# A change to a kernel

A Trainium2 kernel in raw Bass. Each change is traced through the code before it is run; then its result is given, and at the end why.

## The inputs

The reference program's inputs, by name, type and shape:

~~~text
L0_attn_x: float32 [8, 256, 256]
L0_attn_Wq: float32 [256, 256]
L0_attn_bq: float32 [256]
L0_attn_Wk: float32 [64, 256]
L0_attn_bk: float32 [64]
L0_attn_Wv: float32 [64, 256]
L0_attn_bv: float32 [64]
L0_attn_Wo: float32 [256, 256]
L0_attn_bo: float32 [256]
L0_attn_q_gain: float32 [16]
L0_ffn_router_w: float32 [8, 256]
L0_ffn_gate_w: float32 [8, 512, 256]
L0_ffn_up_w: float32 [8, 512, 256]
L0_ffn_down_w: float32 [8, 256, 512]
~~~

## The kernel

This version passes the check below. Parts that the changes do not touch are left out, as marked.

~~~python
from contextlib import ExitStack
import numpy as np
import concourse.bass as bass
from concourse import mybir
F32, F16, BF16 = (mybir.dt.float32, mybir.dt.float16, mybir.dt.bfloat16)
I32 = mybir.dt.int32
ALU, ACT, AX = (mybir.AluOpType, mybir.ActivationFunctionType, mybir.AxisListType)
P = 128
B, S, D = (8, 256, 256)
H, KVH = (16, 4)
HD = D // H
E, I = (8, 512)
# ... lines 13 to 16 left out
BT = 4
BLK = BT * P
KD = D // P
KI = I // P
QKVW = D + 2 * KVH * HD
QK = H + KVH
G = H // KVH
# ... lines 24 to 31 left out
RANGES = {'pre': (3, 3), 'fp': (4, 31), 'wp': (3, 7), 'ff': (4, 35), 'ap': (8, 23), 'qk': (9, 24), 'a3': (10, 25), 'hd': (12, 27), 'pw': (13, 28), 'os': (14, 29), 'op': (15, 30), 'st': (24, 35)}
CUTS = sorted({n for a, b in RANGES.values() for n in (a, b + 1) if n >= 4} | {5, 7})
RUNS = list(zip(CUTS, CUTS[1:]))
def active(n):
    return {f for f, (a, b) in RANGES.items() if a <= n <= b}
class Lane:
    def __init__(self, sem, stage, labels, extra=0):
        self.sem, self.labels = (sem, labels)
# ... lines 40 to 44 left out
    def at(self, n, label):
        return (self.sem, self.value(n, label))
def build(nc, d):
    with ExitStack() as ctx:
        def sb(name, shape, dt):
            return ctx.enter_context(nc.sbuf_tensor(name, shape, dt))
        def sem(name):
            return ctx.enter_context(nc.semaphore(name))
        X = sb('X', [P, NT, D], F32)
        W = sb('W', [P, E, 2, 3, W3], F16)
        room = sb('room', [P, 3 * W3], F32)
# ... lines 56 to 62 stand in the diff
        def part(*shape):
            nonlocal used
            size = int(np.prod(shape))
# ... lines 66 to 73 left out
        HS = sb('HS', [P, 2, 2, KI, BLK], F16)
# ... lines 75 to 85 left out
        RW = sb('RW', [P, KD, E], F32)
        WQKV = sb('WQKV', [P, KD, QKVW], F32)
        WO = sb('WO', [P, KD, D], F32)
# ... lines 89 to 95 left out
        NSIN = sb('NSIN', [P, 2, HD // 2], F32)
        ident = sb('ident', [P, P], F32)
        ident16 = sb('ident16', [P, P], F16)
# ... lines 99 to 105 stand in the diff
        EC = sb('EC', [P, 1], F32)
        PR = sb('PR', [P, E], F32)
        EQ = sb('EQ', [P, E, E], F32)
# ... lines 109 to 121 stand in the diff
        VS = sb('VS', [P, 3, 2, KVH, VW], BF16)
        QT = sb('QT', [P, 2, 2, H // 2, P], F16)
        KT = sb('KT', [P, 2, KVH, 2, 2, P], F16)
        MX = sb('MX', [P, 2, G], F32)
        NB = sb('NB', [P, 2, G], F32)
# ... lines 127 to 129 left out
        OS = sb('OS', [P, D], F32)
        OT = sb('OT', [P, KD, P], F32)
        GB = [ctx.enter_context(nc.psum_tensor(f'G{i}', [P, BLK], F32)) for i in range(2)]
        UB = [ctx.enter_context(nc.psum_tensor(f'U{i}', [P, BLK], F32)) for i in range(2)]
        YB = ctx.enter_context(nc.psum_tensor('YB', [P, BLK], F32))
        BA, BB, BC = (ctx.enter_context(nc.psum_tensor(f'B{c}', [P, BLK], F32)) for c in 'ABC')
# ... lines 136 to 138 left out
        s_w = [sem(f's_w{j}') for j in range(3)]
        s_early = [sem(f's_early{j}') for j in range(3)]
        s_i1, s_i2 = (sem('s_i1'), sem('s_i2'))
# ... lines 142 to 156 stand in the diff
        def steps(eng, body):
            for a, b in RUNS:
                if b - a == 1:
                    body(a, active(a))
# ... lines 161 to 169 left out
        def had(n, act):
            return active(n - 1) if isinstance(n, int) else act
        def pe_gu(eng, n, act, i):
# ... lines 173 to 185 left out
            for j, bank in ((0, GB[i % 2]), (1, UB[i % 2])):
# ... lines 187 to 189 left out
                for k in range(KD):
                    for wl, xl in ((0, 0), (0, 1), (1, 0)):
                        if new and wl == 1 and (k == 0):
                            eng.wait_ge(*L['v_wp'].at(n if h else n - 1, f'lo.{j}.{1 - h}'))
                        mm = eng.matmul(bank[:, :], W[:, e, wl, j, k * I + m * P:k * I + (m + 1) * P], XS16[:, xpar(n), xl, k, :, :].rearrange('p a b -> p (a b)'), start=q == 0, stop=q == 3 * KD - 1)
                        q += 1
            mm.then_inc(L['p_gu'].sem, 1)
        def y_bank(act, i):
            return YB if i % 2 == 0 or act & {'hd', 'pw'} else BC
        def pe_y(eng, n, act, i, bank=None, ks=range(KI)):
# ... lines 200 to 202 left out
            bank = bank or y_bank(act, i)
# ... lines 204 to 213 left out
            for k in ks:
                for hl, wl in ((0, 0), (0, 1), (1, 0)):
                    if m == 0 and wl == 0:
                        eng.wait_ge(*L['g_ff' if hl else 'a_ff'].at(n if h else n - 1, f"{('lo' if hl else 'hi')}{KI * par + k}"))
                    mm = eng.matmul(bank[:, 0:D], HS[:, par, hl, k, m * P:(m + 1) * P], W[:, e, wl, 2, k * D:(k + 1) * D], start=k + hl + wl == 0, stop=k == KI - 1 and hl == 1)
            if ks[-1] == KI - 1:
                mm.then_inc(L['p_y'].sem, 1)
        def pe_tp(eng, lane, ready, n, k_, bank, c):
            eng.wait_ge(*L[ready].at(n, 'xn'))
            for k in range(KD):
                mm = eng.transpose(bank[:, c + k * P:c + (k + 1) * P], LN[k_][4][:, k * P:(k + 1) * P], ident[:, :])
            mm.then_inc(L[lane].sem, 1)
        def pe_lg(eng, n, bank):
            eng.wait_ge(*L['a_xt'].at(n, 'xt'))
            for k in range(KD):
# ... lines 229 to 246 stand in the diff
            eng.wait_ge(*L['v_a3'].at(n, 'klo1'))
            eng.wait_ge(*L['a_a3'].at(n, 'khi1'))
            qs = QS[:, :, :, :].rearrange('p h s c -> p (h s c)')
            ks = KS[:, :, :, :, :].rearrange('p h u s c -> p (h u s c)')
            a16, b16 = (BA[:, :].bitcast(F16), BB[:, :].bitcast(F16))
            for j in range(H // 2):
                mm = eng.transpose(a16[:, j * P:(j + 1) * P], qs[:, j * P:(j + 1) * P], ident16[:, :])
            mm.then_inc(L['p_a3'].sem, 1)
            for j in range(KVH):
                mm = eng.transpose(b16[:, j * P:(j + 1) * P], ks[:, j * P:(j + 1) * P], ident16[:, :])
            mm.then_inc(L['p_a3'].sem, 1)
        def pe_scores(eng, n, act, it):
            par, kv = ((n - 12) // 2 % 2, 2 * (n % 2) + it)
            if it == 0:
                eng.wait_ge(*L['a_a3'].at(n - 1 if 'a3' in act else 25, 'qe'))
                eng.wait_ge(*L['v_a3'].at(n - 1 if 'a3' in act else 25, 'ke1'))
            if it == 0:
# ... lines 264 to 274 stand in the diff
            mm.then_inc(L['p_hd'].sem, 1)
            if it == 0:
# ... lines 277 to 318 stand in the diff
                    o = BC[:, (qt * G + g) * VW:(qt * G + g + 1) * VW]
# ... lines 320 to 333 stand in the diff
                mm = eng.transpose(BB[:, k * P:(k + 1) * P], OS[:, k * P:(k + 1) * P], ident[:, :])
            mm.then_inc(L['p_op'].sem, 1)
# ... lines 336 to 342 stand in the diff
            for k in range(KD):
                mm = eng.matmul(BB[:, D:2 * D], OT[:, k, :], WO[:, k, :], start=k == 0, stop=k == KD - 1)
            mm.then_inc(L['p_op'].sem, 1)
        def pe_body(eng, n, act):
            for p in range(16):
# ... lines 348 to 350 left out
                elif not (isinstance(n, int) and n == 4 and (i < 4)):
                    pe_y(eng, n, act, i)
                if p == 0 and isinstance(n, int) and (n == RANGES['qk'][0]):
                    eng.wait_ge(s_aw, 16 * 11)
                if p == 0 and 'qk' in act:
# ... lines 356 to 363 stand in the diff
                    if 'hd' in act:
                        eng.wait_ge(*L['a_hd'].at(n, 'e0.3'))
# ... lines 366 to 385 stand in the diff
                    if 'hd' in act:
                        eng.wait_ge(*L['a_hd'].at(n, 'e1.3'))
                    elif 'a3' in act:
                        eng.wait_ge(*L['a_a3'].at(n, 'qe'))
                    elif 'ap' in act:
                        eng.wait_ge(*L['a_ap'].at(n, 'xt'))
# ... lines 392 to 399 stand in the diff
            eng.wait_ge(*L['v_ff'].at(n - 1 if i < 2 else n, f'h{(i - 2) % 8}'))
            apart(eng, n - 1 if i < 2 else n)
            eng.activation(TS[:, i % 2, :], GB[i % 2][:, :], ACT.Tanh, scale=TSC[:, e, :]).then_inc(L['a_ff'].sem, 1)
# ... lines 403 to 407 left out
            eng.activation(HS[:, h, 0, m, :], H32[:, i % 2, :], ACT.Copy).then_inc(L['a_ff'].sem, 1)
# ... lines 409 to 418 left out
            eng.activation(EX[:, :], bank[:, 0:E], ACT.Exp, bias=NM[:, 0:1], accum_out=ES[:, 0:1]).then_inc(L['a_rt'].sem, 1)
        def act_wp(eng, n, x, js):
# ... lines 421 to 424 left out
            for j in js:
                eng.activation(W[:, e, 0, j, :], raw[:, j, :], ACT.Copy, scale=SCW[:, j:j + 1]).then_inc(L['a_wp'].sem, 1)
                if j == 2:
                    eng.activation(raw[:, j, :], raw[:, j, :], ACT.Copy, scale=SCW[:, j:j + 1]).then_inc(L['a_wp'].sem, 1)
# ... lines 429 to 435 stand in the diff
                    s, p = (BA[:, g * P:(g + 1) * P], P32[:, 0, g, :])
                else:
                    s = (BB, BC)[g // 2][:, g % 2 * 2 * P:(g % 2 + 1) * 2 * P].rearrange('p (a b) -> p a b', a=2)
# ... lines 439 to 448 stand in the diff
                eng.wait_ge(*L['p_qk'].at(n, 'qkv'))
            eng.activation(LN['a'][5][:, :, :].rearrange('p a b -> p (a b)'), BA[:, D:2 * D], ACT.Copy).then_inc(L['a_ap'].sem, 1)
        def act_a3_hi(eng, n):
            eng.wait_ge(*L['v_a3'].at(n, 'r'))
            eng.wait_ge(*L['p_a3'].at(n - 1, 'kt'))
            q = RA[:, 0:H * HD].rearrange('p (h c) -> p h c', c=HD)
            k = RA[:, H * HD:].rearrange('p (h c) -> p h c', c=HD)
            eng.activation(QS[:, :, 0:4:2, :], q.unsqueeze(2).broadcast_to([P, H, 2, HD]), ACT.Copy).then_inc(L['a_a3'].sem, 1)
            for s in range(2):
                eng.activation(KS[:, :, :, s, :], k.unsqueeze(2).broadcast_to([P, KVH, 2, HD]), ACT.Copy).then_inc(L['a_a3'].sem, 1)
# ... lines 459 to 461 left out
            eng.activation(QT[:, (n - 10) // 2 % 2, n % 2, :, :].rearrange('p a b -> p (a b)'), BA[:, :].bitcast(F16), ACT.Copy).then_inc(L['a_a3'].sem, 1)
# ... lines 463 to 465 left out
            eng.activation(OT[:, :, :].rearrange('p a b -> p (a b)'), BB[:, 0:D], ACT.Copy).then_inc(L['a_op'].sem, 1)
# ... lines 467 to 473 left out
                    eng.activation(EX4[:, :, :], LG4[:, :, :], ACT.Exp).then_inc(L['a_pre'].sem, 1)
# ... lines 475 to 504 left out
            eng.scalar_tensor_tensor(TS[:, i % 2, :], TS[:, i % 2, :], 1.0, GB[i % 2][:, :], ALU.add, ALU.mult).then_inc(L['v_ff'].sem, 1)
# ... lines 506 to 510 left out
            eng.scalar_tensor_tensor(H32[:, i % 2, :], TS[:, i % 2, :], H_C, UB[i % 2][:, :], ALU.mult, ALU.mult).then_inc(L['v_ff'].sem, 1)
# ... lines 512 to 519 left out
            eng.tensor_tensor(WTC[:, h, :], WT[:, blk(n), :, e], CF[:, e, :].broadcast_to([P, BT]), ALU.mult).then_inc(L['v_wc'].sem, 1)
        def dve_y(eng, n, act, i, bank=None):
# ... lines 522 to 527 left out
            eng.scalar_tensor_tensor(x, (bank or y_bank(act, i))[:, 0:D], WTC[:, 1 - h, m:m + 1], x, ALU.mult, ALU.add).then_inc(L['v_y'].sem, 1)
        def dve_ln(eng, n, lane, k, t):
            ST, MV, VE, _, _, _ = LN[k]
# ... lines 531 to 536 left out
        def dve_xn(eng, n, lane, glane, k, t, free):
            _, MV, _, RS, XN, _ = LN[k]
# ... lines 539 to 541 left out
        def dve_split(eng, n):
            XT = LN['f'][5]
# ... lines 544 to 547 left out
            eng.tensor_scalar(XS16[:, par, 0, :, c, :], XT[:, :, :], XS, None, ALU.mult).then_inc(L['v_sp'].sem, 1)
            eng.wait_ge(*L['v_sp'].at(n, 'xh'))
            eng.scalar_tensor_tensor(XS16[:, par, 1, :, c, :], XT[:, :, :], XS, XS16[:, par, 0, :, c, :], ALU.mult, ALU.subtract).then_inc(L['v_sp'].sem, 1)
        def dve_rt1(eng, n, bank):
            eng.wait_ge(*L['p_lg'].at(n, 'lg'))
            eng.tensor_reduce(NM[:, :], bank[:, 0:E], AX.X, ALU.max, negate=True).then_inc(L['v_rt'].sem, 1)
        def dve_rt2(eng, n):
            eng.wait_ge(*L['a_rt'].at(n, 'ex'))
            eng.reciprocal(EC[:, :], ES[:, :]).then_inc(L['v_rt'].sem, 1)
            eng.wait_ge(*L['v_rt'].at(n, 'rc'))
            eng.tensor_scalar(PR[:, :], EX[:, :], EC[:, 0:1], None, ALU.mult).then_inc(L['v_rt'].sem, 1)
# ... lines 559 to 561 left out
            eng.tensor_tensor(EQ[:, :, :], pf, pe, ALU.is_equal).then_inc(L['v_rt'].sem, 1)
            eng.tensor_tensor(GT[:, :, :], pf, pe, ALU.is_gt).then_inc(L['v_rt'].sem, 1)
        def dve_rt3(eng, n):
            eng.wait_ge(*L['g_rt'].at(n, 'bp'))
            eng.tensor_reduce(CUM[:, :], EQ[:, :, :], AX.X, ALU.add).then_inc(L['v_rt'].sem, 1)
            eng.wait_ge(*L['v_rt'].at(n, 'cum'))
            eng.scalar_tensor_tensor(WT[:, n // BT % (NT // BT), n % BT, :], CUM[:, :], TOP_P, PR[:, :], ALU.is_le, ALU.mult).then_inc(L['v_rt'].sem, 1)
# ... lines 569 to 576 left out
                eng.tensor_reduce(MXW[:, j:j + 1], raw[:, j, :], AX.X, ALU.max, apply_absolute_value=True).then_inc(L['v_wp'].sem, 1)
# ... lines 578 to 580 left out
            eng.tensor_scalar(MAW[:, :], MAW[:, :], 1e-30, None, ALU.max).then_inc(L['v_wp'].sem, 1)
            eng.wait_ge(*L['v_wp'].at(n, f'cl{x}'))
            eng.tensor_scalar(PEW[:, :].bitcast(I32), MAW[:, :].bitcast(I32), 2139095040, None, ALU.bitwise_and).then_inc(L['v_wp'].sem, 1)
            eng.wait_ge(*L['v_wp'].at(n, f'pe{x}'))
            eng.reciprocal(SCW[:, :], PEW[:, :]).then_inc(L['v_wp'].sem, 1)
            eng.wait_ge(*L['v_wp'].at(n, f'rc{x}'))
            eng.tensor_scalar(SCW[:, :], SCW[:, :], 2.0 ** WTOP, None, ALU.mult).then_inc(L['v_wp'].sem, 1)
            eng.tensor_scalar(TSC[:, e, :], PEW[:, 0:1], TANH_C, None, ALU.mult).then_inc(L['v_wp'].sem, 1)
            eng.tensor_tensor(GUD[:, :], PEW[:, 0:1], PEW[:, 1:2], ALU.mult).then_inc(L['v_wp'].sem, 1)
            eng.wait_ge(*L['v_wp'].at(n, f'gu{x}'))
            eng.tensor_scalar(CF[:, e, :], GUD[:, :], PEW[:, 2:3], CF_C, ALU.mult, ALU.mult).then_inc(L['v_wp'].sem, 1)
# ... lines 592 to 594 left out
            eng.scalar_tensor_tensor(W[:, e, 1, j, :], loaded(n, x)[:, j, :], SCW[:, j:j + 1], W[:, e, 0, j, :], ALU.mult, ALU.subtract).then_inc(L['v_wp'].sem, 1)
# ... lines 596 to 598 left out
            eng.tensor_tensor(QKV[:, :], BA[:, 0:QKVW], BQKV[:, :], ALU.add).then_inc(L['v_qk'].sem, 1)
        def dve_ss(eng, n):
            eng.wait_ge(*L['g_qk'].at(n, 'sq'))
            eng.tensor_reduce(SS[:, :], SQ[:, :].rearrange('p (h c) -> p h c', c=HD), AX.X, ALU.add).then_inc(L['v_qk'].sem, 1)
            eng.wait_ge(*L['v_qk'].at(n, 'ss'))
            eng.tensor_scalar(MS[:, :], SS[:, :], 1.0 / HD, RMS_EPS, ALU.mult, ALU.add).then_inc(L['v_qk'].sem, 1)
# ... lines 605 to 611 stand in the diff
            eng.tensor_tensor(RB[:, :, a, :], q4[:, :, 1 - a, :], table[:, n % 2, :].unsqueeze(1).broadcast_to([P, QK, HD // 2]), ALU.mult).then_inc(L['v_a3'].sem, 1)
        def dve_r(eng, n):
            eng.wait_ge(*L['v_a3'].at(n, 'rb1'))
            eng.wait_ge(*L['g_a3'].at(n, 'ra'))
            eng.tensor_tensor(RA[:, :], RA[:, :], RB[:, :, :, :].rearrange('p h a c -> p (h a c)'), ALU.add).then_inc(L['v_a3'].sem, 1)
# ... lines 617 to 620 left out
            eng.tensor_tensor(QS[:, :, 1:4:2, :], q.unsqueeze(2).broadcast_to([P, H, 2, HD]), QS[:, :, 0:4:2, :], ALU.subtract).then_inc(L['v_a3'].sem, 1)
            eng.wait_ge(*L['a_a3'].at(n, 'khi1'))
            for s in range(2):
                eng.tensor_tensor(KS[:, :, :, 2 + s, :], k.unsqueeze(2).broadcast_to([P, KVH, 2, HD]), KS[:, :, :, s, :], ALU.subtract).then_inc(L['v_a3'].sem, 1)
        def dve_ke(eng, n, act):
# ... lines 626 to 630 left out
            for h in range(2):
                lo, hi = (h * P // 2, (h + 1) * P // 2)
                eng.tensor_copy(KT[lo:hi, par, :, h, t, :], b16[lo:hi, :, :]).then_inc(L['v_a3'].sem, 1)
        def dve_max(eng, n, it, qt):
            kv = 2 * (n % 2) + it
# ... lines 636 to 638 left out
                eng.tensor_reduce(out, x, AX.X, ALU.max).then_inc(L['v_hd'].sem, 1)
# ... lines 640 to 642 left out
                eng.scalar_tensor_tensor(NB[:, qt, :], MX[:, qt, :], -1.0, AG[:, kv, :], ALU.mult, ALU.mult).then_inc(L['v_hd'].sem, 1)
            if qt == 0:
# ... lines 645 to 648 left out
                bias(0, f'mx{it}.0')
            else:
                top(2)
                bias(1, f'mx{it}.2')
# ... lines 653 to 659 stand in the diff
            eng.reciprocal(RC[:, :], o[:, :, VW - 1]).then_inc(L[lane].sem, 1)
            eng.tensor_reduce(RD[:, :, :], o[:, :, 0:3 * HD].rearrange('p g (s c) -> p g c s', s=3), AX.X, ALU.add).then_inc(L[lane].sem, 1)
        def dve_ob(eng, n, lane, sfx, m, kv):
            eng.wait_ge(*L[lane].at(n, f'rd{sfx}'))
            eng.tensor_tensor(OB[:, (m - 12) // 2 % 2, :, kv, :].rearrange('p t (g c) -> p t g c', c=HD), RD[:, :, :].rearrange('p (t g) c -> p t g c', t=2), RC[:, :].rearrange('p (t g) -> p t g', t=2).unsqueeze(3).broadcast_to([P, 2, G, HD]), ALU.mult).then_inc(L[lane].sem, 1)
# ... lines 665 to 668 left out
            eng.tensor_tensor(x, BB[:, D:2 * D], x, ALU.add).then_inc(L['v_op'].sem, 1)
# ... lines 670 to 702 left out
        def dve_body(eng, n, act):
# ... lines 704 to 706 left out
            for p in range(16):
                i = p // 2
                if p == 0 and 'fp' in act:
                    dve_fp_ready(eng, n, act)
                    dve_ln(eng, n, 'v_ln', 'f', n % NT)
                if p == 0 and 'a3' in act:
                    dve_qn(eng, n)
                if p == 1 and 'qk' in act:
                    dve_qb(eng, n)
# ... lines 716 to 723 stand in the diff
                if p in (3, 11):
                    if 'hd' in act:
# ... lines 726 to 728 left out
                    if 'hd' in act:
                        dve_max(eng, n, p // 8, 1)
                if p == 3 and 'ap' in act:
                    dve_xn(eng, n, 'v_al', 'g_al', 'a', n - 8, 'p_ap')
                if p == 5 and 'a3' in act:
# ... lines 734 to 739 stand in the diff
                    dve_wc(eng, n, act, 0)
                if p == 9 and 'a3' in act:
# ... lines 742 to 749 stand in the diff
                if 'wp' in act and (not (last and p > 7)):
                    if p % 8 == 1:
# ... lines 752 to 768 left out
                if p % 2 == 0:
# ... lines 770 to 775 left out
                    if p in (6, 14) and 'wp' in act and (not (last and p == 14)):
                        dve_wlo(eng, n, p // 8, 1)
                    if p == 2 and 'ap' in act:
                        eng.wait_ge(*L['v_y'].at(n, 'y0'))
# ... lines 780 to 790 stand in the diff
                    dve_wc(eng, n, act, 1)
                if p == 15 and 'fp' in act:
# ... lines 793 to 796 left out
            eng.tensor_tensor(HS[:, h, 1, m, :], H32[:, i % 2, :], HS[:, h, 0, m, :], ALU.subtract).then_inc(L['g_ff'].sem, 1)
        def pool_rs(eng, n, vlane, glane, k):
            _, _, VE, RS, _, _ = LN[k]
# ... lines 800 to 803 left out
            eng.tensor_tensor(EQ[:, :, :], EQ[:, :, :], LOW[:, :, :], ALU.mult).then_inc(L['g_rt'].sem, 1)
            eng.wait_ge(*L['g_rt'].at(n, 'eq'))
            eng.tensor_tensor(EQ[:, :, :], EQ[:, :, :], GT[:, :, :], ALU.add).then_inc(L['g_rt'].sem, 1)
            eng.wait_ge(*L['g_rt'].at(n, 'b'))
            eng.tensor_tensor(EQ[:, :, :], EQ[:, :, :], PR[:, :].unsqueeze(1).broadcast_to([P, E, E]), ALU.mult).then_inc(L['g_rt'].sem, 1)
        def pool_rank4(eng):
            lane = L['g_pre']
            eq = EQ4[:, :, :, :].rearrange('p a b c -> p a (b c)')
# ... lines 812 to 820 left out
            eng.partition_all_reduce(MAW[:, :], MXW[:, :], P, bass.bass_isa.ReduceOp.max).then_inc(L['g_wp'].sem, 1)
        def pool_wlo(eng, n, x):
            e = 2 * (n - 4) + 1 + x
            eng.wait_ge(*L['a_wp'].at(n, f'sc{x}.2'))
            eng.tensor_tensor(W[:, e, 1, 2, :], loaded(n, x)[:, 2, :], W[:, e, 0, 2, :], ALU.subtract).then_inc(L['g_wp'].sem, 1)
        def pool_bo(eng, n):
            eng.wait_ge(*L['v_al'].at(n, 'xn'))
# ... lines 828 to 835 stand in the diff
            eng.tensor_tensor(RR[:, :], MS[:, :], MH[:, :], ALU.pow).then_inc(L['g_qk'].sem, 1)
            eng.wait_ge(*L['g_qk'].at(n, 'rr'))
            eng.tensor_tensor(RR[:, 0:H], RR[:, 0:H], SGN[:, :], ALU.mult).then_inc(L['g_qk'].sem, 1)
        def pool_ra(eng, n):
            eng.wait_ge(*L['v_a3'].at(n, 'qn'))
# ... lines 841 to 843 left out
            eng.tensor_tensor(RA[:, :].rearrange('p (h c) -> p h c', c=c8), QN[:, :].rearrange('p (h c) -> p h c', c=c8), COS[:, n % 2, :].unsqueeze(1).broadcast_to([P, 2 * QK, c8]), ALU.mult).then_inc(L['g_a3'].sem, 1)
# ... lines 845 to 868 left out
        def pool_body(eng, n, act):
            first = isinstance(n, int) and n == 4
            last = isinstance(n, int) and n == 7
            for p in range(16):
                i = p // 2
                if p == 0 and 'fp' in act:
                    pool_rs(eng, n, 'v_ln', 'g_ln', 'f')
                if p == 1 and 'a3' in act:
                    pool_ra(eng, n)
                if 'wp' in act and (not (last and p > 7)):
                    if p % 8 == 3:
# ... lines 880 to 886 stand in the diff
                if first and p == 5:
                    pool_rank4(eng)
                if isinstance(n, int) and p == 0 and (n == RANGES['ap'][0]):
                    eng.wait_ge(s_aw, 16 * 11)
                if isinstance(n, int) and p == 0 and (n == RANGES['qk'][0]):
# ... lines 892 to 895 left out
                if p == 14 and 'fp' in act:
                    pool_rank(eng, n)
                if p % 2 == 1:
                    pool_lo(eng, n, i)
# ... lines 900 to 906 stand in the diff
                    pool_v(eng, n)
        block = ctx.enter_context(nc.Block())
        @block.sync
        def _(eng):
            xt = d['x'].rearrange('(n p) d -> p n d', p=P)
# ... lines 912 to 937 left out
            for e in range(3, E):
                load_next(e)
# ... lines 940 to 952 stand in the diff
                eng.dma_start(d['out'][t, :, :], X[:, t, :]).then_inc(s_st, 16)
            eng.wait_ge(s_st, 16 * NT)
# ... lines 955 to 977 left out
        def _(eng):
            give_credit(eng, 'a_')
            eng.dma_start(RW[:, :, :], d['rw']).then_inc(s_rw, 16)
            for t in range(BT):
                eng.wait_ge(*L['p_pre'].at(3, f'tp{t}'))
                bank = (GB[0], UB[0], GB[1], UB[1])[t][:, 0:D]
# ... lines 984 to 988 left out
        def _(eng):
# ... lines 990 to 994 left out
            def xl(t):
# ... lines 996 to 1012 left out
            lg = YB[:, 0:BT * E].rearrange('p (t e) -> p t e', t=BT)
# ... lines 1014 to 1022 left out
        def _(eng):
# ... lines 1024 to 1026 left out
            for t in range(BT):
                eng.wait_ge(*L['v_pre'].at(3, f'xn{t}'))
                bank = (GB[0], UB[0], GB[1], UB[1])[t]
                for k in range(KD):
                    mm = eng.transpose(bank[:, k * P:(k + 1) * P], XN4[:, t, k * P:(k + 1) * P], ident[:, :])
                mm.then_inc(L['p_pre'].sem, 1)
            for t in range(BT):
                eng.wait_ge(*L['a_pre'].at(3, f'xt{t}'))
                for k in range(KD):
                    mm = eng.matmul(YB[:, t * E:(t + 1) * E], XT4[:, t, k, :], RW[:, k, :], start=k == 0, stop=k == KD - 1)
# ... lines 1037 to 1071 left out
~~~

## The check

Each version is built for the chip and then run in the instruction-level simulator with its race detector on. The run must end, and the outputs must be finite and agree with the reference within bounds. A version can fail by a data race, a semaphore race, a deadlock, NaN or inf, wrong values, a read of memory that it has not written, or a refusal by the build. The simulator fills memory that was never written with NaN and refuses most reads of bytes that still belong to an earlier tile.

## Change 1, to the kernel above

~~~diff
--- before.py
+++ after.py
@@ -56,7 +56,10 @@
         stage = room[:, :].rearrange('p (j w) -> p j w', j=3)
         NP3 = 3 * G * P
         P32 = room[:, 0:NP3].rearrange('p (b g k) -> p b g k', b=3, g=G)
-        PH, PL = (room[:, NP3 + j * NP3 // 2:NP3 + (j + 1) * NP3 // 2].bitcast(F16).rearrange('p (b g k) -> p b g k', b=3, g=G) for j in range(2))
+        PH = room[:, NP3:NP3 + NP3 // 2].bitcast(F16).rearrange('p (b g k) -> p b g k', b=3, g=G)
+        PLT = room[:, NP3 + NP3 // 2:2 * NP3].bitcast(F16).rearrange('p (b g q) -> p b g q', b=3, g=G)
+        PL = room[:, 0:NP3 // 2].bitcast(F16).rearrange('p (b g k) -> p b g k', b=3, g=G)
+        PHT = sb('PHT', [P, 3, G, P], F16)
         early = W[:, E - 2, :, :, :].rearrange('p a j w -> p (a j w)').bitcast(F32).rearrange('p (j w) -> p j w', j=3)
         scratch = W[:, E - 1, :, :, :].rearrange('p a j w -> p (a j w)').bitcast(F32)
         used = 0
@@ -99,7 +102,9 @@
         MB = sb('MB', [P, G, P], F16)
         LOW = sb('LOW', [P, E, E], F32)
         MH = sb('MH', [P, QK], F32)
-        LN = {k: (sb(f'ST{k}', [P, 6], F32), sb(f'MV{k}', [P, 2], F32), sb(f'VE{k}', [P, 1], F32), sb(f'RS{k}', [P, 1], F32), sb(f'XN{k}', [P, D], F32), sb(f'XT{k}', [P, KD, P], F32)) for k in ('f', 'a')}
+        RB = sb('RB', [P, QK, 2, HD // 2], F32)
+        XNa = RB[:, :, :, :].rearrange('p h a c -> p (h a c)')[:, 0:D]
+        LN = {k: (sb(f'ST{k}', [P, 6], F32), sb(f'MV{k}', [P, 2], F32), sb(f'VE{k}', [P, 1], F32), sb(f'RS{k}', [P, 1], F32), sb('XNf', [P, D], F32) if k == 'f' else XNa, sb(f'XT{k}', [P, KD, P], F32)) for k in ('f', 'a')}
         NM = sb('NM', [P, 1], F32)
         EX = sb('EX', [P, E], F32)
         ES = sb('ES', [P, 1], F32)
@@ -109,13 +114,12 @@
         GT = sb('GT', [P, E, E], F32)
         CUM = sb('CUM', [P, E], F32)
         QKV = sb('QKV', [P, QKVW], F32)
-        SQ = sb('SQ', [P, QK * HD], F32)
         SS = sb('SS', [P, QK], F32)
         MS = sb('MS', [P, QK], F32)
         RR = sb('RR', [P, QK], F32)
         QN = sb('QN', [P, QK * HD], F32)
+        SQ = QN
         RA = sb('RA', [P, QK * HD], F32)
-        RB = sb('RB', [P, QK, 2, HD // 2], F32)
         QS = sb('QS', [P, H, 4, HD], F16)
         KS = sb('KS', [P, KVH, 2, 4, HD], F16)
         VR = sb('VR', [P, 2, KVH, HD], F32)
@@ -142,15 +146,18 @@
         s_ag, s_apart = (sem('s_ag'), sem('s_apart'))
         N_I1 = 8
         s_st = sem('s_st')
+        s_thi, s_tlo = (sem('s_thi'), sem('s_tlo'))
         items = range(2)
         L = {}
-        for name, stage_, labels in [('p_gu', 'ff', [f'gu{i}' for i in range(8)]), ('p_y', 'ff', [f'y{i}' for i in range(8)]), ('p_fp', 'fp', ['tp']), ('p_lg', 'fp', ['lg']), ('p_ap', 'ap', ['tp']), ('p_qk', 'qk', ['qkv']), ('p_a3', 'a3', ['qt', 'kt']), ('p_hd', 'hd', ['sa0', 'sb0', 'pt0.0', 'pt0.1', 'pt0.2', 'pv0', 'sa1', 'sb1', 'pt1.0', 'pt1.1', 'pt1.2']), ('p_pw', 'pw', ['pv']), ('p_op', 'op', ['tp', 'mm']), ('a_ff', 'ff', [f'{s}{i}' for i in range(8) for s in ('tanh', 'hi')]), ('a_xt', 'fp', ['xt']), ('a_rt', 'fp', ['ex']), ('a_wp', 'wp', [f'{s}{x}.{j}' for x in items for s, j in (('hi', 0), ('hi', 1), ('hi', 2), ('sc', 2))]), ('a_ap', 'ap', ['xt']), ('a_a3', 'a3', ['qhi', 'khi0', 'khi1', 'qe']), ('a_hd', 'hd', [f'{s}{x}.{i}' for x in items for s, c in (('e', 8), ('h', 3)) for i in range(c)]), ('a_op', 'op', ['ot']), ('p_pre', 'pre', ['tp0', 'tp1', 'tp2', 'tp3', 'lg']), ('a_pre', 'pre', [f'{s}{t}' for t in range(BT) for s in ('xt', 'xh')] + ['ex']), ('v_pre', 'pre', [f'{s}{t}' for s in ('stats', 'aggr') for t in range(BT)] + ['eps'] + [f'{s}{t}' for s in ('xn', 'xl') for t in range(BT)] + ['mx', 'sub', 'sum', 'rc', 'p', 'eq', 'gt', 'cum', 'wt']), ('g_pre', 'pre', ['rs', 'eq', 'b', 'bp']), ('v_ff', 'ff', [f'{s}{i}' for i in range(8) for s in ('t', 'h')]), ('v_y', 'ff', [f'y{i}' for i in range(8)]), ('v_wc', 'ff', ['wc0', 'wc1']), ('v_ln', 'fp', ['stats', 'aggr', 'eps', 'xn']), ('v_sp', 'fp', ['xh', 'xl']), ('v_rt', 'fp', ['mx', 'rc', 'p', 'eq', 'gt', 'cum', 'wt']), ('v_wp', 'wp', [f'{s}{x}' for x in items for s in ('mx.0.', 'mx.1.', 'mx.2.', 'cl', 'pe', 'rc', 'sc', 'tsc', 'gu', 'cf', 'lo.0.', 'lo.1.')]), ('v_al', 'ap', ['stats', 'aggr', 'eps', 'xn']), ('v_qk', 'qk', ['qb', 'ss', 'ms']), ('v_a3', 'a3', ['qn', 'rb0', 'rb1', 'r', 'qlo', 'klo0', 'klo1', 'ke0', 'ke1']), ('v_hd', 'hd', ['mx0.0', 'mx0.1', 'nb0.0', 'mx0.2', 'nb0.1', 'l0.0', 'l0.1', 'l0.2', 'rc0', 'rd0', 'ob0', 'mx1.0', 'mx1.1', 'nb1.0', 'mx1.2', 'nb1.1', 'l1.0', 'l1.1', 'l1.2']), ('v_pw', 'pw', ['rc', 'rd', 'ob']), ('v_op', 'op', ['ad']), ('g_ff', 'ff', [f'lo{i}' for i in range(8)]), ('g_ln', 'fp', ['rs']), ('g_rt', 'fp', ['eq', 'b', 'bp']), ('g_wp', 'wp', [f'{s}{x}' for x in items for s in ('ar', 'lo.2.')]), ('g_al', 'ap', ['rs', 'bo']), ('g_qk', 'qk', ['sq', 'rr', 'sg', 'v1', 'r1', 'v2', 'r2', 'v3']), ('g_a3', 'a3', ['ra']), ('g_os', 'os', ['os']), ('g_hd', 'hd', ['k0.0', 'k0.1', 'k1.0', 'k1.1'])]:
+        for name, stage_, labels in [('p_gu', 'ff', [f'gu{i}' for i in range(8)]), ('p_y', 'ff', [f'y{i}' for i in range(8)]), ('p_fp', 'fp', ['tp']), ('p_lg', 'fp', ['lg']), ('p_ap', 'ap', ['tp']), ('p_qk', 'qk', ['qkv']), ('p_a3', 'a3', ['qt', 'kt']), ('p_hd', 'hd', ['sa0', 'sb0', 'sa1', 'sb1', 'pv0']), ('p_pw', 'pw', ['pv']), ('p_op', 'op', ['tp', 'mm']), ('a_ff', 'ff', [f'{s}{i}' for i in range(8) for s in ('tanh', 'hi')]), ('a_xt', 'fp', ['xt']), ('a_rt', 'fp', ['ex']), ('a_wp', 'wp', [f'{s}{x}.{j}' for x in items for s, j in (('hi', 0), ('hi', 1), ('hi', 2), ('sc', 2))]), ('a_ap', 'ap', ['xt']), ('a_a3', 'a3', ['qhi', 'khi0', 'khi1', 'qe']), ('a_hd', 'hd', [f'{s}{x}.{i}' for x in items for s, c in (('e', 8), ('h', 3)) for i in range(c)]), ('a_op', 'op', ['ot']), ('p_pre', 'pre', ['tp0', 'tp1', 'tp2', 'tp3', 'lg']), ('a_pre', 'pre', [f'{s}{t}' for t in range(BT) for s in ('xt', 'xh')] + ['ex']), ('v_pre', 'pre', [f'{s}{t}' for s in ('stats', 'aggr') for t in range(BT)] + ['eps'] + [f'{s}{t}' for s in ('xn', 'xl') for t in range(BT)] + ['mx', 'sub', 'sum', 'rc', 'p', 'eq', 'gt', 'cum', 'wt']), ('g_pre', 'pre', ['rs', 'eq', 'b', 'bp']), ('v_ff', 'ff', [f'{s}{i}' for i in range(8) for s in ('t', 'h')]), ('v_y', 'ff', [f'y{i}' for i in range(8)]), ('v_wc', 'ff', ['wc0', 'wc1']), ('v_ln', 'fp', ['stats', 'aggr', 'eps', 'xn']), ('v_sp', 'fp', ['xh', 'xl']), ('v_rt', 'fp', ['mx', 'rc', 'p', 'eq', 'gt', 'cum', 'wt']), ('v_wp', 'wp', [f'{s}{x}' for x in items for s in ('mx.0.', 'mx.1.', 'mx.2.', 'cl', 'pe', 'rc', 'sc', 'tsc', 'gu', 'cf', 'lo.0.', 'lo.1.')]), ('v_al', 'ap', ['stats', 'aggr', 'eps', 'xn']), ('v_qk', 'qk', ['qb', 'ss', 'ms']), ('v_a3', 'a3', ['qn', 'rb0', 'rb1', 'r', 'qlo', 'klo0', 'klo1', 'ke0', 'ke1']), ('v_hd', 'hd', ['mx0.0', 'mx0.1', 'nb0.0', 'mx0.2', 'nb0.1', 'l0.0', 'l0.1', 'l0.2', 'mx1.0', 'mx1.1', 'nb1.0', 'mx1.2', 'nb1.1', 'rc0', 'rd0', 'ob0', 'l1.0', 'l1.1', 'l1.2']), ('v_pw', 'pw', ['rc', 'rd', 'ob']), ('v_op', 'op', ['ad']), ('g_ff', 'ff', [f'lo{i}' for i in range(8)]), ('g_ln', 'fp', ['rs']), ('g_rt', 'fp', ['eq', 'b', 'bp']), ('g_wp', 'wp', [f'{s}{x}' for x in items for s in ('ar', 'lo.2.')]), ('g_al', 'ap', ['rs', 'bo']), ('g_qk', 'qk', ['sq', 'rr', 'sg', 'v1', 'r1', 'v2', 'r2', 'v3']), ('g_a3', 'a3', ['ra']), ('g_os', 'os', ['os']), ('g_hd', 'hd', ['k0.0', 'k0.1', 'k1.0', 'k1.1'])]:
             extra = {'p_y': 4, 'v_y': 4, 'a_wp': 4, 'v_wp': 12, 'g_wp': 2}.get(name, 0)
             L[name] = Lane(sem(name), stage_, labels, extra)
         def give_credit(eng, prefix):
             for name, lane in L.items():
                 if name.startswith(prefix):
                     eng.sem_inc(lane.sem, lane.credit)
+        def turned(n, it):
+            return 16 * (2 * (n - 12) + it + 2)
         def apart(eng, n):
             if not isinstance(n, int):
                 eng.sem_inc(s_apart, 1)
@@ -229,18 +236,17 @@
                 mm = eng.matmul(bank[:, 0:E], LN['f'][5][:, k, :], RW[:, k, :], start=k == 0, stop=k == KD - 1)
             mm.then_inc(L['p_lg'].sem, 1)
         def pe_qkv(eng, n, act):
-            if 'hd' in had(n, act):
-                eng.wait_ge(*L['v_hd'].at(n - 1, 'l1.0'))
-            else:
-                eng.wait_ge(*L['a_rt'].at(n - 1, 'ex'))
+            eng.wait_ge(*L['a_rt'].at(n - 1, 'ex'))
             eng.wait_ge(*L['a_ap'].at(n - 1, 'xt'))
             for k in range(KD):
                 mm = eng.matmul(BA[:, 0:QKVW], LN['a'][5][:, k, :], WQKV[:, k, :], start=k == 0, stop=k == KD - 1)
             mm.then_inc(L['p_qk'].sem, 1)
         def pe_a3(eng, n, act):
             if 'hd' in act:
-                eng.wait_ge(*L['v_hd'].at(n, 'l0.0'))
-                eng.wait_ge(*L['v_hd'].at(n, 'l0.1'))
+                eng.wait_ge(*L['a_hd'].at(n, 'e0.7'))
+                eng.wait_ge(*L['a_xt'].at(n, 'xt'))
+                if 'ap' in act:
+                    eng.wait_ge(*L['a_ap'].at(n, 'xt'))
             else:
                 eng.wait_ge(*L['a_ap'].at(n, 'xt'))
                 eng.wait_ge(*L['v_a3'].at(n - 1, 'ke1'))
@@ -264,11 +270,11 @@
                 if 'qk' in act:
                     eng.wait_ge(*L['v_qk'].at(n, 'qb'))
                 else:
-                    eng.wait_ge(*L['v_hd'].at(n - 1, 'l1.0'))
+                    eng.wait_ge(*L['a_rt'].at(n - 1, 'ex'))
             elif 'a3' in act:
                 eng.wait_ge(*L['a_a3'].at(n, 'qe'))
             else:
-                eng.wait_ge(*L['v_hd'].at(n, 'l0.0'))
+                eng.wait_ge(*L['a_xt'].at(n, 'xt'))
             for jj in range(2):
                 eng.matmul(BA[:, jj * 2 * P:(jj + 1) * 2 * P], QT[:, par, 0, 2 * kv + jj, :], KT[:, par, kv, :, 0, :], start=jj == 0, stop=False, skip_group_check=True)
             mm = eng.matmul(BA[:, :], ident16[:, :], MB[:, :, :].rearrange('p a b -> p (a b)'), start=False, stop=True, skip_group_check=True)
@@ -277,42 +283,25 @@
                 if 'op' in act:
                     eng.wait_ge(*L['a_op'].at(n, 'ot'))
                 elif 'hd' in had(n, act):
-                    eng.wait_ge(*L['v_hd'].at(n - 1, 'l1.1'))
+                    eng.wait_ge(*L['a_hd'].at(n - 1, 'e1.7'))
                 else:
                     eng.wait_ge(*L['v_a3'].at(n - 1, 'ke1'))
-                if 'pw' in act:
-                    eng.wait_ge(*L['v_pw'].at(n, 'rd'))
+                if 'hd' in had(n, act):
+                    eng.wait_ge(*L['v_hd'].at(n - 1, 'rd0'))
             else:
                 if 'op' in act:
                     eng.wait_ge(*L['v_op'].at(n, 'ad'))
                 else:
                     eng.wait_ge(*L['v_a3'].at(n, 'ke1'))
-                eng.wait_ge(*L['v_hd'].at(n, 'rd0'))
+                if 'pw' in act:
+                    eng.wait_ge(*L['v_pw'].at(n, 'rd'))
             for jj, bank in ((0, BB), (1, BC)):
                 eng.matmul(bank[:, :], QT[:, par, 1, 2 * kv + jj, :], KT[:, par, kv, :, :, :].rearrange('p a b c -> p (a b c)'), start=True, stop=False, skip_group_check=True)
                 mm = eng.matmul(bank[:, :].rearrange('p (a b) -> p a b', a=2)[:, :, P:2 * P], ident16[:, :], MB[:, 0:2, :], start=False, stop=True, skip_group_check=True)
             mm.then_inc(L['p_hd'].sem, 1)
-        def pe_pt(eng, n, act, it):
-            for b, bank in enumerate((BA, BB, BC)):
-                if b == 0:
-                    eng.wait_ge(*L['g_hd'].at(n, f'k{it}.0'))
-                elif b == 1:
-                    eng.wait_ge(*L['a_hd'].at(n, f'e{it}.7'))
-                else:
-                    eng.wait_ge(*L['g_hd'].at(n, f'k{it}.1'))
-                if b:
-                    eng.wait_ge(*L['a_hd'].at(n, f'e{it}.7'))
-                elif it:
-                    eng.wait_ge(*L['a_rt'].at(n, 'ex'))
-                elif 'ap' in act:
-                    eng.wait_ge(*L['a_ap'].at(n, 'xt'))
-                else:
-                    eng.wait_ge(*L['a_xt'].at(n, 'xt'))
-                for g in range(G):
-                    mm = eng.transpose(bank[:, g * P:(g + 1) * P], P32[:, b, g, :], ident[:, :])
-                mm.then_inc(L['p_hd'].sem, 1)
-        def pe_pv(eng, lane, m, ready, kv):
-            eng.wait_ge(*L['v_hd'].at(m, ready))
+        def pe_pv(eng, lane, m, it, kv):
+            eng.wait_ge(s_thi, turned(m, it))
+            eng.wait_ge(s_tlo, turned(m, it))
             par = (m - 12) // 2 % 3
             for qt in range(2):
                 for g in range(G):
@@ -320,14 +309,14 @@
                     terms = [(0, 0)] if qt == 0 else [(1, 0), (2, 1)]
                     q = 0
                     for b, kt in terms:
-                        for ph in (PH, PL):
+                        for ph in (PHT, PLT):
                             mm = eng.matmul(o, ph[:, b, g, :], VS[:, par, kt, kv, :], start=q == 0, stop=q == 2 * len(terms) - 1)
                             q += 1
             mm.then_inc(L[lane].sem, 1)
         def pe_op_tp(eng, n, act):
             if 'pw' in act:
-                eng.wait_ge(*L['v_hd'].at(n - 1, 'l1.1'))
-            else:
+                eng.wait_ge(*L['a_hd'].at(n - 1, 'e1.7'))
+            if 'op' in had(n, act):
                 eng.wait_ge(*L['v_op'].at(n - 1, 'ad'))
             eng.wait_ge(*L['g_os'].at(n - 1, 'os'))
             for k in range(KD):
@@ -336,7 +325,7 @@
         def pe_op_mm(eng, n, act):
             if 'a3' not in act:
                 if 'hd' in act:
-                    eng.wait_ge(*L['v_hd'].at(n, 'l0.1'))
+                    eng.wait_ge(*L['a_hd'].at(n, 'e0.7'))
                 else:
                     eng.wait_ge(*L['a_op'].at(n, 'ot'))
             eng.wait_ge(*L['a_op'].at(n, 'ot'))
@@ -356,8 +345,12 @@
                     pe_qkv(eng, n, act)
                 if p == 0 and 'op' in act:
                     pe_op_tp(eng, n, act)
-                if p == 1 and 'pw' in act:
-                    pe_pv(eng, 'p_pw', n - 1, 'l1.2', 2 * ((n + 1) % 2) + 1)
+                if p == 6 and 'pw' in act:
+                    if 'hd' in act:
+                        eng.wait_ge(*L['a_hd'].at(n, 'e0.7'))
+                    else:
+                        eng.wait_ge(*L['v_hd'].at(n - 1, 'rd0'))
+                    pe_pv(eng, 'p_pw', n - 1, 1, 2 * ((n + 1) % 2) + 1)
                 if p == 2 and 'hd' in act:
                     pe_scores(eng, n, act, 0)
                 if p == 5 and 'fp' in act:
@@ -366,20 +359,19 @@
                     elif 'qk' in act:
                         eng.wait_ge(*L['v_qk'].at(n, 'qb'))
                     elif 'hd' in had(n, act):
-                        eng.wait_ge(*L['v_hd'].at(n - 1, 'l1.0'))
+                        eng.wait_ge(*L['a_rt'].at(n - 1, 'ex'))
                     elif 'fp' in had(n, act):
                         eng.wait_ge(*L['a_rt'].at(n - 1, 'ex'))
                     pe_tp(eng, 'p_fp', 'v_ln', n, 'f', BA, 0)
                     if 'ap' in act:
                         pe_tp(eng, 'p_ap', 'v_al', n, 'a', BA, D)
-                if p == 6 and 'hd' in act:
-                    pe_pt(eng, n, act, 0)
                 if p == 8 and 'a3' in act:
                     pe_a3(eng, n, act)
                 if p == 8 and 'op' in act:
                     pe_op_mm(eng, n, act)
-                if p == 9 and 'hd' in act:
-                    pe_pv(eng, 'p_hd', n, 'l0.2', 2 * (n % 2))
+                if p == 14 and 'hd' in act:
+                    eng.wait_ge(*L['a_hd'].at(n, 'e1.7'))
+                    pe_pv(eng, 'p_hd', n, 0, 2 * (n % 2))
                 if p == 10 and 'hd' in act:
                     pe_scores(eng, n, act, 1)
                 if p == 13 and 'fp' in act:
@@ -392,8 +384,6 @@
                     else:
                         eng.wait_ge(*L['a_xt'].at(n, 'xt'))
                     pe_lg(eng, n, BA)
-                if p == 14 and 'hd' in act:
-                    pe_pt(eng, n, act, 1)
         def act_tanh(eng, n, i):
             e = n % 4 * 2 + i // 4
             eng.wait_ge(*L['p_gu'].at(n, f'gu{i}'))
@@ -429,7 +419,7 @@
         def act_exps(eng, n, it, qt, heads):
             kv = 2 * (n % 2) + it
             eng.wait_ge(*L['v_hd'].at(n, f'nb{it}.{qt}'))
-            eng.wait_ge(*L['p_hd'].at(n if it else n - 1, 'pt0.2' if it else 'pt1.2'))
+            eng.wait_ge(s_tlo, turned(n, it - 1))
             apart(eng, n if it else n - 1)
             for g in heads:
                 if qt == 0:
@@ -439,10 +429,13 @@
                     p = P32[:, 1:3, g, :]
                 eng.activation(p, s, ACT.Exp, bias=NB[:, qt, g:g + 1], scale=AG[:, kv, g:g + 1]).then_inc(L['a_hd'].sem, 1)
         def act_ph(eng, n, it):
-            eng.wait_ge(*L['p_hd' if it else 'p_pw'].at(n, 'pv0' if it else 'pv'))
-            for b, bank in enumerate((BA, BB, BC)):
-                eng.wait_ge(*L['p_hd'].at(n, f'pt{it}.{b}'))
-                eng.activation(PH[:, b, :, :].rearrange('p a b -> p (a b)'), bank[:, :], ACT.Copy).then_inc(L['a_hd'].sem, 1)
+            eng.wait_ge(s_thi, turned(n, it - 1))
+            for b in range(3):
+                if b == 1:
+                    eng.wait_ge(*L['a_hd'].at(n, f'e{it}.7'))
+                else:
+                    eng.wait_ge(*L['g_hd'].at(n, f'k{it}.{b // 2}'))
+                eng.activation(PH[:, b, :, :].rearrange('p a b -> p (a b)'), P32[:, b, :, :].rearrange('p a b -> p (a b)'), ACT.Copy).then_inc(L['a_hd'].sem, 1)
         def act_ap_xt(eng, n):
             eng.wait_ge(*L['p_ap'].at(n, 'tp'))
             if not (isinstance(n, int) and n == 8):
@@ -605,7 +598,9 @@
         def dve_qn(eng, n):
             eng.wait_ge(*L['g_qk'].at(n - 1, 'sg'))
             eng.tensor_tensor(QN[:, :].rearrange('p (h c) -> p h c', c=HD), QKV[:, 0:QK * HD].rearrange('p (h c) -> p h c', c=HD), RR[:, :].unsqueeze(2).broadcast_to([P, QK, HD]), ALU.mult).then_inc(L['v_a3'].sem, 1)
-        def dve_rb(eng, n, a):
+        def dve_rb(eng, n, a, act):
+            if a == 0 and 'ap' in had(n, act):
+                eng.wait_ge(*L['p_ap'].at(n - 1, 'tp'))
             eng.wait_ge(*L['v_a3'].at(n, 'qn'))
             q4 = QN[:, :].rearrange('p (h a c) -> p h a c', a=2, c=HD // 2)
             table = (SIN, NSIN)[a]
@@ -653,7 +648,9 @@
         def dve_pl(eng, n, it, bs):
             for b in bs:
                 eng.wait_ge(*L['a_hd'].at(n, f'h{it}.{b}'))
-                eng.tensor_tensor(PL[:, b, :, :].rearrange('p a b -> p (a b)'), (BA, BB, BC)[b][:, :], PH[:, b, :, :].rearrange('p a b -> p (a b)'), ALU.subtract).then_inc(L['v_hd'].sem, 1)
+                if b:
+                    eng.wait_ge(*L['v_hd'].at(n, f'l{it}.{b - 1}'))
+                eng.tensor_tensor(PL[:, b, :, :].rearrange('p a b -> p (a b)'), P32[:, b, :, :].rearrange('p a b -> p (a b)'), PH[:, b, :, :].rearrange('p a b -> p (a b)'), ALU.subtract).then_inc(L['v_hd'].sem, 1)
         def dve_sum(eng, n, lane, sfx, plane, plabel):
             o = BC[:, 0:2 * G * VW].rearrange('p (g c) -> p g c', c=VW)
             eng.wait_ge(*L[plane].at(n, plabel))
@@ -716,8 +713,8 @@
                 if p == 1 and 'fp' in act:
                     dve_xn(eng, n, 'v_ln', 'g_ln', 'f', n % NT, 'p_fp')
                 if p == 1 and 'a3' in act:
-                    dve_rb(eng, n, 1)
-                if p == 2 and 'pw' in act:
+                    dve_rb(eng, n, 1, act)
+                if p == 7 and 'pw' in act:
                     dve_sum(eng, n, 'v_pw', '', 'p_pw', 'pv')
                 if p == 2 and 'a3' in act:
                     dve_r(eng, n)
@@ -734,6 +731,9 @@
                     dve_a3_lo(eng, n)
                 if p == 5 and 'qk' in act:
                     dve_ss(eng, n)
+                if p == 15 and 'hd' in act:
+                    dve_sum(eng, n, 'v_hd', '0', 'p_hd', 'pv0')
+                    dve_ob(eng, n, 'v_hd', '0', n, 2 * (n % 2))
                 if p in (7, 15) and 'hd' in act:
                     dve_pl(eng, n, p // 8, (0, 1, 2))
                 if p == 8:
@@ -742,8 +742,6 @@
                     dve_ke(eng, n, act)
                 if p == 9 and 'op' in act:
                     dve_op(eng, n)
-                if p == 10 and 'hd' in act:
-                    dve_sum(eng, n, 'v_hd', '0', 'p_hd', 'pv0')
                 if p == 14 and 'fp' in act:
                     dve_rt1(eng, n, BA)
                     dve_rt2(eng, n)
@@ -780,11 +778,9 @@
                         dve_ln(eng, n, 'v_al', 'a', n - 8)
                     dve_t(eng, n, i)
                     if p == 0 and 'a3' in act:
-                        dve_rb(eng, n, 0)
-                    if p == 2 and 'pw' in act:
+                        dve_rb(eng, n, 0, act)
+                    if p == 8 and 'pw' in act:
                         dve_ob(eng, n, 'v_pw', '', n - 1, 2 * ((n + 1) % 2) + 1)
-                    if p == 10 and 'hd' in act:
-                        dve_ob(eng, n, 'v_hd', '0', n, 2 * (n % 2))
                     dve_h(eng, n, i)
                 if p == 15:
                     dve_y(eng, n, act, 7)
@@ -828,8 +824,10 @@
             apart(eng, n)
             x = X[:, n - 8, :]
             eng.tensor_tensor(x, x, BO[:, :], ALU.add).then_inc(L['g_al'].sem, 1)
-        def pool_sq(eng, n):
+        def pool_sq(eng, n, act):
             eng.wait_ge(*L['v_qk'].at(n, 'qb'))
+            if 'a3' in act:
+                eng.wait_ge(*L['v_a3'].at(n, 'rb1'))
             eng.tensor_tensor(SQ[:, :], QKV[:, 0:QK * HD], QKV[:, 0:QK * HD], ALU.mult).then_inc(L['g_qk'].sem, 1)
         def pool_rr(eng, n):
             eng.wait_ge(*L['v_qk'].at(n, 'ms'))
@@ -880,7 +878,7 @@
                         pool_wp(eng, n, p // 8)
                 if p == 2 and 'ap' in act:
                     pool_rs(eng, n, 'v_al', 'g_al', 'a')
-                if p == 4 and 'os' in act:
+                if p == 10 and 'os' in act:
                     pool_os(eng, n, act)
                 if p == 4 and 'ap' in act:
                     pool_bo(eng, n)
@@ -900,7 +898,7 @@
                 if 'wp' in act and p % 8 == 7 and (not (last and p > 7)):
                     pool_wlo(eng, n, p // 8)
                 if p == 3 and 'qk' in act:
-                    pool_sq(eng, n)
+                    pool_sq(eng, n, act)
                 if p == 7 and 'qk' in act:
                     pool_rr(eng, n)
                 if p == 9 and 'qk' in act:
@@ -940,13 +938,26 @@
             def store(n, t):
                 eng.wait_ge(*L['v_y'].at(n, 'y3'))
                 eng.dma_start(d['out'][t, :, :], X[:, t, :]).then_inc(s_st, 16)
-            for a, b in RUNS:
-                if 'st' in active(a):
-                    if b - a == 1:
-                        store(a, a - 24)
-                    else:
-                        with eng.Fori(a, b) as n:
-                            store(n, n - 24)
+            def turn(n, it):
+                eng.wait_ge(*L['a_hd'].at(n, f'h{it}.2'))
+                if it:
+                    eng.wait_ge(*L['p_pw'].at(n, 'pv'))
+                else:
+                    eng.wait_ge(*L['p_hd'].at(n - 1, 'pv0'))
+                eng.dma_start_transpose(PHT[:, :, :, :].rearrange('p b g q -> p (b g) q'), PH.rearrange('p b g k -> p (b g k)')).then_inc(s_thi, 16)
+                eng.wait_ge(*L['v_hd'].at(n, f'l{it}.2'))
+                eng.dma_start_transpose(PLT[:, :, :, :].rearrange('p b g q -> p (b g) q'), PL.rearrange('p b g k -> p (b g k)')).then_inc(s_tlo, 16)
+            def sp_body(n, act):
+                if 'hd' in act:
+                    turn(n, 0)
+                if 'st' in act:
+                    store(n, n - 24)
+                if 'hd' in act:
+                    turn(n, 1)
+            eng.sem_inc(s_thi, 16)
+            eng.sem_inc(s_tlo, 16)
+            for n in range(RANGES['hd'][0], RANGES['st'][1] + 1):
+                sp_body(n, active(n))
             for m in range(BT):
                 t = NT - BT + m
                 eng.wait_ge(*L['v_y'].at(36, f'y{m}'))
~~~

### Trace

1. Hunks in the diff's order.
 - `PH` keeps room[1536:2304]. New `PLT` takes room[2304:3072], `PL` moves to room[0:768] over `P32`, and new SBUF `PHT` is added.
 - `XNa` becomes a view of the first 256 elements of `RB`; `SQ = QN`.
 - New semaphores `s_thi` and `s_tlo`; the `p_hd` and `v_hd` label lists are reordered; `turned` is added.
 - `pe_qkv`, `pe_a3` and `pe_scores` get new bank waits; `pe_pt` is removed.
 - `pe_pv` reads `PHT`/`PLT`; `pe_op_tp` and `pe_op_mm` get new waits.
 - PE body: the `pw` product moves from p 1 to p 6, and the `pv0` product from p 9 to p 14.
 - ScalarE: `act_exps` waits on `s_tlo`; `act_ph` reads `P32` instead of the banks and waits on `s_thi`.
 - VectorE: `dve_rb` waits on `p_ap`, `dve_pl` reads `P32`, sums and `ob` move to p 7/8 and 15.
 - Pool: `pool_sq` waits on `rb1`; `pool_os` moves to p 10.
 - SP: `turn` issues two DMA transposes per item; the loop is unrolled in Python from 12 to 35.

2. Space and views. NP3 = 3·4·128 = 1536 floats. 2·NP3 = 3072, which equals 3·W3 if W3 = KD·I = 1024. `PHT` adds 3072 bytes, while the separate `XNa` (1024) and `SQ` (20·16·4 = 1280) go away. Growth is 768 bytes, and the total cannot be formed from the printed lines.

3. Does `PL` over `P32` destroy values still needed? `PL[b]` covers floats 256b..256b+255 and `P32[b]` covers 512b..512b+511. For b = 0 each 2-byte output lands at or behind its own 4-byte input, and a `tensor_tensor` has no 2-port mode. For b = 1 the output is floats 256..511, in `P32[0]`; its ScalarE reader `h.0` was waited for, and `dve_pl` now has `if b: eng.wait_ge(*L['v_hd'].at(n, f'l{it}.{b - 1}'))`. For b = 2 the output is 512..767 in `P32[1]`, read by `h.1` and `l.1`, both finished. The next exps overwrite this area only after `eng.wait_ge(s_tlo, turned(n, it - 1))`, when the low transpose has read it.

4. Label order. PE issues scores(0) at p 2 (sa0, sb0), scores(1) at p 10 (sa1, sb1), then `pv0` at p 14, matching `'sa0', 'sb0', 'sa1', 'sb1', 'pv0'`. VectorE at p 15 runs sum and ob before `dve_pl` for item 1, matching `'nb1.1', 'rc0', 'rd0', 'ob0', 'l1.0'`. The counts agree.

5. Transpose semaphore values. SP adds 16 first. `turned(12, -1)` = 16, `turned(12, 0)` = 32, `turned(12, 1)` = 48, and `turned(27, 1)` = 528. There are 32 transposes per semaphore, so 16 + 512 = 528. Can two on one semaphore be in flight? The next high transpose waits on `h{it}.2`, whose `act_ph` waited for the previous full count. The next low one waits on `l{it}.2`, which follows exps that waited on `s_tlo`. They are serial. The Trainium skill's DMA page says a DMA semaphore must be 0 at first DMA use, and here it holds 16. The printed waits count from 16 consistently, so this remains a risk without a printed refusal.

6. Transpose operands. The data are 2-byte, the destination is SBUF, there are 128 partitions and the issuer is SP. Both transposes share one issuer, so the two-stream corruption rule is not met by them.

7. `QN`/`SQ`. `pool_sq` at n overwrites `QN`, read by `dve_rb` and `pool_ra`. The added `rb1` wait covers VectorE, with rb0 earlier on the same lane. `pool_ra` at p 1 precedes `pool_sq` at p 3 on Pool, and `pool_lo` ahead of `pool_sq` waits for `hi1`, which follows `dve_r` and its wait for `ra`. `dve_qn` at the next n waits on `sg` of n-1, after the square sums were consumed.

8. `RB`/`XNa`. `dve_r` at p 2 reads `RB`, then `dve_xn` at p 3 writes `XNa` behind its wait for `g_al` `rs`, which follows `eps`, a VectorE increment made after `dve_r`. PE reads it in `pe_tp`; the next `dve_rb` with a = 0 waits for `p_ap` of n-1. This reuse is ordered.

9. Banks. `pe_tp` at p 5 writes BA behind `e0.3`; `pe_a3` writes BB behind `e0.7`; `pe_lg` at p 13 writes BA behind `e1.3`. BC: the `pw` product comes behind `e0.7`, scores(1) behind `v_pw` `rd`, `pv0` behind `e1.7`, and the next scores(0) behind `rd0` of n-1. With BA, scores(0) follows `qb` or `a_rt` `ex`. No uncovered reader shows in these lines.

10. Who reads `PHT` before each rewrite? The sequence is: high part of turn(n,0) writes it; `pe_pv(eng, 'p_hd', n, 0, ...)` at PE p 14 reads it; turn(n,1) rewrites it; `pe_pv(eng, 'p_pw', n - 1, 1, ...)` at p 6 of n+1 reads it; turn(n+1,0) rewrites it. So turn(n,1) needs `p_hd` `pv0` of n, and turn(n,0) needs `p_pw` `pv` of n.

11. What `turn` waits for: `if it: eng.wait_ge(*L['p_pw'].at(n, 'pv'))`, `else: eng.wait_ge(*L['p_hd'].at(n - 1, 'pv0'))`. Each names the reader before the last one. The removed waits in `act_ph` were `'p_hd' if it else 'p_pw'` with `'pv0' if it else 'pv'`, the opposite pairing.

12. First trips, n = 12. turn(12,0): high and low transposes reach 32. PE at p 14 waits for `e1.7` and the two semaphores at 32, then runs matmuls reading `PHT`. ScalarE after `e1.7` runs `act_ph(12, 1)`: it waits `s_thi` ≥ 32, `k1.0`, `e1.7` and `k1.1`, none of which follows `pv0`. It increments `h1.2`. SP waits `h1.2` and `p_pw` at 12; `pw` starts at 13, so that is only credit. It then issues the high transpose into `PHT`.

13. Can another chain order it? In turn(12,0) SP waited for `h0.2`, `pv0` of 11 (credit) and `l0.2`, none of which follows `pv0` of 12. VectorE waits for `pv0` at p 15 in `dve_sum`, but that precedes `l1.*`, and the high transpose is issued before SP waits `l1.2`. Thus `PLT` is protected by VectorE order (likewise at p 7 for `pw`), while `PHT` is not. Pool's `pool_rank` hangs on `lg` from PE p 13, issued before p 14. The ScalarE body and Pool mask lines are left out; what their printed functions wait for includes no event after `pv0`.

14. Middle trip, n = 13. PE at p 6 waits `e0.7`, then reads turn(12,1)'s `PHT`. ScalarE goes from `e0.7` through `act_ph(13, 0)`, and SP needs only `h0.2` and `p_hd` `pv0` of 12. The high transpose may start with no order against that product. The same gap recurs to n = 27, where turn(27,1) against `pv0` is again unguarded. `store` waits on `y3` of n, which stands before turn(n,1) and precedes p 14, so it does not help.

15. Could this be a hang instead? turn(n,1)'s `p_pw` wait is met at p 6, and turn(n,0)'s `pv0` wait at the previous trip. Nothing waits in a circle; the waits are merely too weak.

16. Weighing. The unordered pair is the SP transpose writing `PHT` against the TensorE reads of the previous item, first at n = 12, item 1. Being an absent dependency, it can be reported even if timing happens to keep values right. A builder objection to the pre-incremented semaphore or the transpose is less supported. The forecast is a data race on `PHT`.

Verdict before the run: it fails with a data race (chance of passing: 10 in 100).

### Result

The version failed with a data race.

~~~text
RaceCondition: Single-core race (core 0)
WRITE(PHT) without proper synchronization with prior op READ(PHT) which is PE instruction #1789, but this WRITE is only synchronized with PE instructions through #1788. The current op is SDMA packets on HWDGE queue of SP (qSPDynamicHW) engines 0,1,2,3,4,5,6,7,8,9,10,11,12,13,14,15 (#41 on engine 0).
Prior Instruction I-10711 :  PE Matmult wait:S[s_tlo]>=32 out=[dt.float32@BC_set:[[512, 128], [1, 49]]] in=[dt.bfloat16@VS_set:[[1176, 128], [1, 49]], dt.float16@PHT_set:[[1536, 128], [1, 128]]] start_tensor_calc=True stop_tensor_calc=False tile_size=(128, 128) tile_position=(0, 0) 
Current Instruction I-118 :  SP DmaTransposeAnt wait:S[p_pw]>=1 out=[dt.float16@PHT_set:[[1536, 128], [128, 12], [1, 128]]] in=[dt.float16@room_set+3072:[[6144, 128], [1, 1536]]] tile_src_rows=16 tile_src_cols=128  update:S[s_thi]+=16
~~~

## Trying a fix

Steps 11 and 12 found it: `pv0` is the matmul waiting `S[s_tlo]>=32`, PE #1789; the transpose into `PHT`, waiting `S[p_pw]>=1`, is ordered only through #1788. `turn` must wait for the latest reader, so its two branches need exchanging, which also cures step 14.

~~~diff
--- before.py
+++ after.py
@@ -942,7 +942,7 @@
                 eng.wait_ge(*L['a_hd'].at(n, f'h{it}.2'))
                 if it:
+                    eng.wait_ge(*L['p_hd'].at(n, 'pv0'))
+                else:
                     eng.wait_ge(*L['p_pw'].at(n, 'pv'))
-                else:
-                    eng.wait_ge(*L['p_hd'].at(n - 1, 'pv0'))
                 eng.dma_start_transpose(PHT[:, :, :, :].rearrange('p b g q -> p (b g) q'), PH.rearrange('p b g k -> p (b g k)')).then_inc(s_thi, 16)
                 eng.wait_ge(*L['v_hd'].at(n, f'l{it}.2'))
~~~

Each high transpose now follows the last product that read `PHT`. No circle appears: `pv0` needs `e1.7` and counts of 32 at n = 12, both supplied before turn(n,1), and `pv` needs only the previous trip's transposes and `e0.7`. At n = 12 `p_pw` is met by credit, as in the old `act_ph`. No count or space changes. The remaining risk is a second fault in the moved products, `pool_os`, or the transpose layout, whose left-out lines cannot be checked. Chance of passing: 77 in 100.

The patched version passed the check.

The pass bears out the forecast: no race is reported and the waits form no circle. The patched version was not run on a chip. The patch cures the fault with the same number of waits. It gives up the freedom of a high transpose to start before the last product that reads `PHT` has finished. "needs only" is too narrow: `pv` also stands behind `pe_scores` and `pe_tp` on the PE queue. The message reports only the pair at n = 12; that the exchange also cures the gap of step 14 is read from the code. For the check no other printed place needed mending.

## Why change 1 failed

The rule comes from the code and the message: a rewrite must be ordered after every read that another engine made of the old contents of its buffer, by its own wait or through another engine's. Before the change `act_ph` held that wait, `'p_hd' if it else 'p_pw'` at n, and so protected `PH`, which the products then read. The Trainium skill's DMA page adds that only the issuing sequencer waits on semaphores, not the DMA engines. A chip could feed new probabilities into the old product; this was not run.

The trace in hindsight. The forecast was right, by the real cause. Steps 10 to 12 decided it and hold: they listed the readers in order, showed that each wait names the reader before the last one, and named the reported pair. Recounted: `turned(27, 1)` = 16·33 = 528 = 16 + 32·16, and growth is 3072 - 1024 - 1280 = 768 bytes. The place of `act_ph` in the ScalarE stream, in steps 12 and 14, and step 13's claim about Pool's `lg` and mask waits, rested on left-out lines. The patched version keeps the 16 added before the first transpose, the `PL` overlay and the bank waits, so the check accepts them. Whether a chip accepts the 16, against the skill's rule that a DMA semaphore be 0 at first use, was not tried.

To carry over. When a buffer's writer moves to another queue, list its writes and reads in order and check that each rewrite is ordered after all reads since the last write, also where the old writer's wait gave that order.
